# A change to a kernel

A Trainium2 kernel in Tile for eight cores. Each change is traced through the code before it is run; then its result is given, and at the end why.

## The inputs

From the reference program:

~~~python
kernel_name = 'mk_flamingo_gated_d1_seqx_r8_024e00'
~~~

The reference program's inputs, by name, type and shape, before any split over the cores:

~~~text
x: bfloat16 [32, 56, 128]
ctx_1024: bfloat16 [32, 1500, 128]
g_xattn: bfloat16 [1]
g_ffn: bfloat16 [1]
L0_xattn_Wq: bfloat16 [128, 1024]
L0_xattn_Wk: bfloat16 [128, 1024]
L0_xattn_Wv: bfloat16 [128, 1024]
L0_xattn_Wo: bfloat16 [1024, 128]
L0_ffn_gamma1: bfloat16 [128]
L0_ffn_Wq: bfloat16 [128, 128]
L0_ffn_bq: bfloat16 [128]
L0_ffn_Wdown: bfloat16 [128, 64]
L0_ffn_bdown: bfloat16 [64]
L0_ffn_Wup: bfloat16 [64, 256]
L0_ffn_bup: bfloat16 [256]
L0_ffn_Wo: bfloat16 [128, 128]
L0_ffn_bo: bfloat16 [128]
L0_ffn_gamma2: bfloat16 [128]
L0_ffn_Wg: bfloat16 [128, 8]
L0_ffn_bg: bfloat16 [8]
L0_ffn_We: bfloat16 [8, 128, 128]
~~~

## The kernel

This version passes the check below.

~~~python
from concourse import mybir
F32 = mybir.dt.float32
BF = mybir.dt.bfloat16
ACTF = mybir.ActivationFunctionType
ALU = mybir.AluOpType
AX = mybir.AxisListType
def input_shard_spec():
    ax = ("core_a", "core_b", "hbm")
    return {"x": (ax, None, None), "ctx_1024": (ax, None, None)}
def kernel(tc, ins, outs):
    nc = tc.nc
    out = outs[0]
    T = 112
    with (
        tc.sbuf_pool(name="sb", bufs=1) as sb,
        tc.psum_pool(name="ps", bufs=8) as ps,
    ):
        def bank(dt=F32):
            return ps.tile([128, 512 if dt == F32 else 1024], dt, name="bank", tag="bank")
        nc.scalar.preload_act_table_set("natural_log_exp_and_others")
        xs = sb.tile([T, 2, 128], BF, name="xs")
        cx = sb.tile([T, 2, 128], BF, name="cx")
        wq = sb.tile([128, 1024], BF, name="wq")
        wk = sb.tile([128, 1024], BF, name="wk")
        wv = sb.tile([128, 1024], BF, name="wv")
        wo = sb.tile([128, 8, 128], BF, name="wo")
        wdn = sb.tile([128, 64], BF, name="wdn")
        wup = sb.tile([64, 256], BF, name="wup")
        fwq = sb.tile([128, 128], BF, name="fwq")
        fwo = sb.tile([128, 128], BF, name="fwo")
        fwe = sb.tile([128, 8, 128], BF, name="fwe")
        fwg = sb.tile([128, 8], BF, name="fwg")
        gam = sb.tile([128, 2], BF, name="gam")
        bdn = sb.tile([64, 1], BF, name="bdn")
        bq_b = sb.tile([T, 128], BF, name="bq_b")
        bup_b = sb.tile([T, 256], BF, name="bup_b")
        bo_b = sb.tile([T, 128], BF, name="bo_b")
        bg_b = sb.tile([T, 8], BF, name="bg_b")
        gg = sb.tile([T, 2], BF, name="gg")
        nc.sync.dma_start(out=xs[:], in_=ins["x"][:, :, :].flatten().rearrange("(t p d) -> p t d", p=T, d=128))
        for b2 in range(2):
            src = ins["ctx_1024"][:, 0:56, :].rearrange("(t b) s d -> b s t d", b=2)[b2]
            nc.scalar.dma_start(out=cx[b2 * 56:b2 * 56 + 56, :, :], in_=src)
        nc.sync.dma_start(out=wk[:], in_=ins["L0_xattn_Wk"][:, :])
        nc.sync.dma_start(out=wq[:], in_=ins["L0_xattn_Wq"][:, :])
        nc.scalar.dma_start(out=wv[:], in_=ins["L0_xattn_Wv"][:, :])
        nc.sync.dma_start(out=wo[:], in_=ins["L0_xattn_Wo"][:, :].rearrange("(h p) d -> p h d", p=128))
        nc.sync.dma_start(out=wdn[:], in_=ins["L0_ffn_Wdown"][:, :])
        nc.sync.dma_start(out=wup[:], in_=ins["L0_ffn_Wup"][:, :])
        nc.sync.dma_start(out=fwq[:], in_=ins["L0_ffn_Wq"][:, :])
        nc.sync.dma_start(out=fwo[:], in_=ins["L0_ffn_Wo"][:, :])
        nc.sync.dma_start(out=fwe[:], in_=ins["L0_ffn_We"][:, :, :].rearrange("e d f -> d e f"))
        nc.sync.dma_start(out=fwg[:], in_=ins["L0_ffn_Wg"][:, :])
        ident = sb.tile([128, 128], BF, name="ident")
        nc.gpsimd.memset(ident[:], 1.0)
        nc.gpsimd.affine_select(out=ident[:], in_=ident[:], pattern=[[-1, 128]], compare_op=ALU.is_equal,
                                fill=0.0, base=0, channel_multiplier=1)
        ctxT = sb.tile([128, 2, 2, 64], BF, name="ctxT")
        nc.gpsimd.memset(ctxT[:], 0.0)
        mask = sb.tile([128, 8, 64], BF, name="mask")
        nc.gpsimd.memset(mask[:], 0.0)
        for b2 in range(2):
            sl = mask[b2 * 64:b2 * 64 + 64, :, :]
            nc.gpsimd.affine_select(out=sl, in_=sl, pattern=[[0, 8], [-1, 64]], compare_op=ALU.is_ge,
                                    fill=-1.0e9, base=0, channel_multiplier=1)
        blk = sb.tile([128, 2], BF, name="blk")
        nc.gpsimd.memset(blk[:], 0.0)
        nc.gpsimd.memset(blk[0:64, 0:1], 1.0)
        nc.gpsimd.memset(blk[64:128, 1:2], 1.0)
        P = sb.tile([128, 2, 8, 2, 64], BF, name="P")
        nc.gpsimd.memset(P[:, :, :, :, 56:64], 0.0)
        def bcast(dst, name, col=None):
            src = ins[name][:].partition_broadcast(T)
            nc.gpsimd.dma_start(out=dst, in_=src)
        bcast(gg[:, 0:1], "g_xattn")
        nc.gpsimd.dma_start(out=gam[:, 0:1], in_=ins["L0_ffn_gamma1"][:].unsqueeze(1))
        nc.gpsimd.dma_start(out=bdn[:], in_=ins["L0_ffn_bdown"][:].unsqueeze(1))
        bcast(bq_b[:], "L0_ffn_bq")
        bcast(bup_b[:], "L0_ffn_bup")
        bcast(bo_b[:], "L0_ffn_bo")
        nc.gpsimd.dma_start(out=gam[:, 1:2], in_=ins["L0_ffn_gamma2"][:].unsqueeze(1))
        bcast(bg_b[:], "L0_ffn_bg")
        bcast(gg[:, 1:2], "g_ffn")
        def stats(src, name):
            st = sb.tile([T, 6], F32, name="st" + name)
            mv = sb.tile([T, 2], F32, name="mv" + name)
            nc.vector.bn_stats(out=st[:], in_=src)
            nc.vector.bn_aggr(out=mv[:], in_=st[:])
            return mv
        def rsqrt(v, n, name):
            l = sb.tile([T, n], F32, name="ln" + name)
            r = sb.tile([T, n], F32, name="rs" + name)
            nc.scalar.activation(out=l[:], in_=v, func=ACTF.Ln)
            nc.scalar.activation(out=r[:], in_=l[:], func=ACTF.Exp, scale=-0.5)
            return r
        xnT = sb.tile([128, 2, T], BF, name="xnT")
        mv1 = [stats(xs[:, t, :], f"a{t}") for t in range(2)]
        var1 = sb.tile([T, 2], F32, name="var1")
        for t in range(2):
            nc.vector.tensor_scalar(out=var1[:, t:t + 1], in0=mv1[t][:, 1:2], scalar1=1e-5, scalar2=None, op0=ALU.add)
        rs1 = rsqrt(var1[:], 2, "a")
        xn = sb.tile([T, 2, 128], BF, name="xn")
        for t in range(2):
            nc.vector.tensor_scalar(out=xn[:, t, :], in0=xs[:, t, :], scalar1=mv1[t][:, 0:1], scalar2=rs1[:, t:t + 1],
                                    op0=ALU.subtract, op1=ALU.mult)
        cps = bank(BF)
        for t in range(2):
            nc.tensor.transpose(cps[:, t * T:(t + 1) * T], cx[:, t, :], ident[0:T, 0:T])
        nc.vector.tensor_copy(out=ctxT[:, :, :, 0:56], in_=cps[:, 0:224].rearrange("p (t b s) -> p t b s", t=2, b=2))
        xps = bank(BF)
        for t in range(2):
            nc.tensor.transpose(xps[:, t * T:(t + 1) * T], xn[:, t, :], ident[0:T, 0:T])
        nc.vector.tensor_copy(out=xnT[:], in_=xps[:, 0:224].rearrange("p (t s) -> p t s", t=2))
        kT = sb.tile([128, 8, 224], BF, name="kT")
        qT = sb.tile([128, 8, 224], BF, name="qT")
        vsb = sb.tile([128, 4, 512], BF, name="vsb")
        eng = [0]
        def evac(o, i):
            if eng[0] % 2 == 0:
                nc.scalar.copy(out=o, in_=i)
            else:
                nc.vector.tensor_copy(out=o, in_=i)
            eng[0] += 1
        for (w, src, dst) in ((wk, ctxT[:, :, :, 0:56], kT), (wq, xnT[:], qT)):
            for g in range(4):
                pb = bank()
                for j in range(2):
                    hp = 2 * g + j
                    nc.tensor.matmul(pb[:, j * 224:(j + 1) * 224], lhsT=w[:, hp * 128:(hp + 1) * 128], rhs=src,
                                     start=True, stop=True)
                evac(dst[:, 2 * g:2 * g + 2, :], pb[:, 0:448].rearrange("p (j n) -> p j n", j=2))
        sc = {}
        negm = sb.tile([128, 2, 2, 8], BF, name="negm")
        for t in range(2):
            for hh in range(2):
                s = bank()
                sc[t, hh] = s
                nc.tensor.matmul(s[:], lhsT=ident[:], rhs=mask[:], start=True, stop=False, skip_group_check=True)
            for hp in range(8):
                for b2 in range(2):
                    b = 2 * t + b2
                    for hh in range(2):
                        h0 = hh * 64
                        nc.tensor.matmul(
                            sc[t, hh][b2 * 64:b2 * 64 + 56, hp * 64:hp * 64 + 56],
                            lhsT=qT[h0:h0 + 64, hp, b * 56:b * 56 + 56],
                            rhs=kT[h0:h0 + 64, hp, b * 56:b * 56 + 56],
                            start=False, stop=False, skip_group_check=True)
            for hh in range(2):
                sv = sc[t, hh][:].rearrange("p (h k) -> p h k", h=8)
                nc.vector.tensor_reduce(out=negm[:, t, hh, :], in_=sv[:, :, 0:56], axis=AX.X, op=ALU.max, negate=True)
                nc.tensor.matmul(sc[t, hh][:], lhsT=ident[:],
                                 rhs=negm[:, t, hh, :].unsqueeze(2).to_broadcast([128, 8, 64]),
                                 start=False, stop=True, skip_group_check=True)
                nc.scalar.activation(out=P[:, t, :, hh, 0:56], in_=sv[:, :, 0:56], func=ACTF.Exp, scale=0.125)
        wv4 = wv[:].rearrange("p (h j v) -> p h j v", h=8, j=2)
        for b in range(4):
            pb = bank()
            for hh in range(2):
                nc.tensor.matmul(pb[hh * 64:hh * 64 + 64, :], lhsT=ctxT[:, b // 2, b % 2, :], rhs=wv4[:, :, hh, :],
                                 start=True, stop=True)
            evac(vsb[:, b, :], pb[:])
        gamf = sb.tile([128, 2], F32, name="gamf")
        nc.vector.tensor_copy(out=gamf[:], in_=gam[:])
        w3 = sb.tile([128, 384], BF, name="w3")
        b3 = sb.tile([T, 384], F32, name="b3")
        pb = bank(BF)
        nc.tensor.transpose(pb[0:64, 0:128], wdn[:], ident[:])
        wdT = sb.tile([64, 128], BF, name="wdT")
        nc.vector.tensor_copy(out=wdT[:], in_=pb[0:64, 0:128])
        pb = bank()
        nc.tensor.matmul(pb[:, 0:256], lhsT=wdT[:], rhs=wup[:], start=True, stop=True)
        kvv = pb[:, 0:256].rearrange("p (g c d) -> p g c d", g=16, c=2)
        nc.vector.tensor_scalar(out=w3[:, 128:256].rearrange("p (g d) -> p g d", g=16), in0=kvv[:, :, 0, :],
                                scalar1=gamf[:, 0:1], scalar2=None, op0=ALU.mult)
        nc.vector.tensor_scalar(out=w3[:, 256:384].rearrange("p (d g) -> p g d", g=16), in0=kvv[:, :, 1, :],
                                scalar1=gamf[:, 0:1], scalar2=None, op0=ALU.mult)
        nc.vector.tensor_scalar(out=w3[:, 0:128], in0=fwq[:], scalar1=gamf[:, 0:1], scalar2=None, op0=ALU.mult)
        pb = bank()
        nc.tensor.matmul(pb[0:T, 0:256], lhsT=bdn[:].to_broadcast([64, T]), rhs=wup[:], start=True, stop=True)
        bkv = pb[0:T, 0:256].rearrange("p (g c d) -> p g c d", g=16, c=2)
        bup4 = bup_b[:].rearrange("p (g c d) -> p g c d", g=16, c=2)
        nc.vector.tensor_copy(out=b3[:, 0:128], in_=bq_b[:])
        nc.vector.tensor_tensor(out=b3[:, 128:256].rearrange("p (g d) -> p g d", g=16), in0=bkv[:, :, 0, :],
                                in1=bup4[:, :, 0, :], op=ALU.add)
        nc.vector.tensor_tensor(out=b3[:, 256:384].rearrange("p (d g) -> p g d", g=16), in0=bkv[:, :, 1, :],
                                in1=bup4[:, :, 1, :], op=ALU.add)
        weg = sb.tile([128, 1024], BF, name="weg")
        wgg = sb.tile([128, 8], BF, name="wgg")
        nc.vector.tensor_scalar(out=weg[:], in0=fwe[:].rearrange("p e f -> p (e f)"), scalar1=gamf[:, 1:2], scalar2=None, op0=ALU.mult)
        nc.vector.tensor_scalar(out=wgg[:], in0=fwg[:], scalar1=gamf[:, 1:2], scalar2=None, op0=ALU.mult)
        tg = sb.tile([T, 2], F32, name="tg")
        nc.vector.tensor_scalar(out=tg[:], in0=gg[:], scalar1=20.0, scalar2=-20.0, op0=ALU.min, op1=ALU.max)
        nc.scalar.activation(out=tg[:], in_=tg[:], func=ACTF.Exp, scale=2.0)
        nc.vector.tensor_scalar(out=tg[:], in0=tg[:], scalar1=1.0, scalar2=None, op0=ALU.add)
        nc.vector.reciprocal(out=tg[:], in_=tg[:])
        nc.vector.tensor_scalar(out=tg[:], in0=tg[:], scalar1=-2.0, scalar2=1.0, op0=ALU.mult, op1=ALU.add)
        PTs = sb.tile([128, 2, 8, 128], BF, name="PTs")
        rr = sb.tile([128, 2, 16], F32, name="rr")
        on = sb.tile([128, 2, 8, 2, 64], BF, name="on")
        oT = sb.tile([128, 2, 8, T], BF, name="oT")
        x1 = sb.tile([T, 2, 128], F32, name="x1")
        fin = sb.tile([T, 2, 128], BF, name="fin")
        for t in range(2):
            pt = bank(BF)
            for hp in range(8):
                nc.tensor.transpose(pt[:, hp * 128:(hp + 1) * 128], P[:, t, hp, :, :].rearrange("p a b -> p (a b)"), ident[:])
            nc.vector.tensor_copy(out=PTs[:, t, :, :], in_=pt[:].rearrange("p (h n) -> p h n", h=8))
            sm = bank()
            for hp in range(8):
                nc.tensor.matmul(sm[:, hp * 2:hp * 2 + 2], lhsT=PTs[:, t, hp, :], rhs=blk[:], start=True, stop=True)
            nc.vector.reciprocal(out=rr[:, t, :], in_=sm[:, 0:16])
            pv = [bank(), bank()]
            for hp in range(8):
                for b2 in range(2):
                    for hh in range(2):
                        h0 = hh * 64
                        nc.tensor.matmul(
                            pv[hh][b2 * 64:b2 * 64 + 64, hp * 64:hp * 64 + 64],
                            lhsT=PTs[h0:h0 + 56, t, hp, b2 * 64:b2 * 64 + 64],
                            rhs=vsb[h0:h0 + 56, 2 * t + b2, hp * 64:hp * 64 + 64],
                            start=True, stop=True)
            r3 = rr[:, t, :].rearrange("p (h j) -> p h j", j=2)
            for hh in range(2):
                nc.vector.tensor_tensor(out=on[:, t, :, hh, :], in0=pv[hh][:].rearrange("p (h v) -> p h v", h=8),
                                        in1=r3[:, :, hh].unsqueeze(2).to_broadcast([128, 8, 64]), op=ALU.mult)
            ot = bank(BF)
            for hp in range(8):
                nc.tensor.transpose(ot[:, hp * 128:(hp + 1) * 128], on[:, t, hp, :, :].rearrange("p a b -> p (a b)"), ident[:])
            nc.scalar.copy(out=oT[:, t, :, :].rearrange("p h (b s) -> p h b s", b=2),
                           in_=ot[:].rearrange("p (h b s) -> p h b s", h=8, b=2)[:, :, :, 0:56])
            ao = bank()
            for hp in range(8):
                nc.tensor.matmul(ao[0:T, 0:128], lhsT=oT[:, t, hp, :], rhs=wo[:, hp, :], start=(hp == 0), stop=(hp == 7))
            nc.vector.scalar_tensor_tensor(out=x1[:, t, :], in0=ao[0:T, 0:128], scalar=tg[:, 0:1], in1=xs[:, t, :],
                                           op0=ALU.mult, op1=ALU.add)
        for t in range(2):
            mv = stats(x1[:, t, :], f"b{t}")
            v2 = sb.tile([T, 2], F32, name=f"v2{t}")
            xc = sb.tile([T, 128], BF, name=f"xc{t}")
            nc.vector.tensor_scalar(out=xc[:], in0=x1[:, t, :], scalar1=mv[:, 0:1], scalar2=None, op0=ALU.subtract)
            nc.vector.tensor_scalar(out=v2[:, 0:1], in0=mv[:, 1:2], scalar1=1.0 + 1e-6, scalar2=1e-11, op0=ALU.mult, op1=ALU.add)
            nc.vector.tensor_scalar(out=v2[:, 1:2], in0=mv[:, 1:2], scalar1=1e-5, scalar2=None, op0=ALU.add)
            rs = rsqrt(v2[:], 2, f"b{t}")
            h0 = sb.tile([T, 128], F32, name=f"h0{t}")
            h0b = sb.tile([T, 128], F32, name=f"h0b{t}")
            nc.gpsimd.tensor_scalar(out=h0[:], in0=x1[:, t, :], scalar1=mv[:, 0:1], scalar2=None, op0=ALU.subtract)
            nc.gpsimd.tensor_scalar(out=h0[:], in0=h0[:], scalar1=rs[:, 1:2], scalar2=None, op0=ALU.mult)
            nc.gpsimd.tensor_tensor(out=h0b[:], in0=h0[:], in1=bo_b[:], op=ALU.add)
            pb = bank(BF)
            nc.tensor.transpose(pb[:, 0:T], xc[:], ident[0:T, 0:T])
            xcT = sb.tile([128, T], BF, name=f"xcT{t}")
            nc.vector.tensor_copy(out=xcT[:], in_=pb[:, 0:T])
            pq = bank()
            nc.tensor.matmul(pq[0:T, 0:384], lhsT=xcT[:], rhs=w3[:], start=True, stop=True)
            qkv = sb.tile([T, 384], BF, name=f"qkv{t}")
            nc.vector.scalar_tensor_tensor(out=qkv[:, 0:256], in0=pq[0:T, 0:256], scalar=rs[:, 0:1], in1=b3[:, 0:256],
                                           op0=ALU.mult, op1=ALU.add)
            nc.vector.scalar_tensor_tensor(out=qkv[:, 256:384], in0=pq[0:T, 256:384], scalar=rs[:, 0:1], in1=b3[:, 256:384],
                                           op0=ALU.mult, op1=ALU.add)
            pr = sb.tile([T, 16, 16, 8], BF, name=f"pr{t}")
            q4 = qkv[:, 0:128].rearrange("p (h d) -> p h d", h=16).unsqueeze(2).to_broadcast([T, 16, 16, 8])
            k4 = qkv[:, 128:256].rearrange("p (g d) -> p g d", g=16).unsqueeze(1).to_broadcast([T, 16, 16, 8])
            nc.vector.tensor_tensor(out=pr[:], in0=q4, in1=k4, op=ALU.mult)
            at = bank()
            prv = pr[:].rearrange("p h g d -> p (h g) d")
            for d in range(8):
                nc.tensor.matmul(at[0:T, 0:256], lhsT=ident[0:T, 0:T], rhs=prv[:, :, d], start=(d == 0), stop=False,
                                 skip_group_check=True)
            av = at[0:T, 0:256].rearrange("p (h g) -> p h g", h=16)
            nm = sb.tile([T, 16], BF, name=f"nm{t}")
            nc.vector.tensor_reduce(out=nm[:], in_=av, axis=AX.X, op=ALU.max, negate=True)
            nc.tensor.matmul(at[0:T, 0:256], lhsT=ident[0:T, 0:T], rhs=nm[:].unsqueeze(2).to_broadcast([T, 16, 16]),
                             start=False, stop=True, skip_group_check=True)
            p2 = sb.tile([T, 16, 16], BF, name=f"p2{t}")
            nc.scalar.activation(out=p2[:], in_=av, func=ACTF.Exp, scale=float(8.0 ** -0.5))
            p4 = p2[:].unsqueeze(2).to_broadcast([T, 16, 8, 16])
            v4 = qkv[:, 256:384].rearrange("p (d g) -> p d g", d=8).unsqueeze(1).to_broadcast([T, 16, 8, 16])
            pr2 = sb.tile([T, 16, 8, 16], BF, name=f"pr2{t}")
            nc.vector.tensor_tensor(out=pr2[:], in0=p4, in1=v4, op=ALU.mult)
            s2 = sb.tile([T, 16], F32, name=f"s2{t}")
            nc.vector.tensor_reduce(out=s2[:], in_=p2[:], axis=AX.X, op=ALU.add)
            nc.vector.reciprocal(out=s2[:], in_=s2[:])
            ov = bank()
            pr2v = pr2[:].rearrange("p h d g -> p (h d) g")
            for g in range(16):
                nc.tensor.matmul(ov[0:T, 0:128], lhsT=ident[0:T, 0:T], rhs=pr2v[:, :, g], start=(g == 0), stop=(g == 15))
            of = sb.tile([T, 16, 8], BF, name=f"of{t}")
            nc.vector.tensor_tensor(out=of[:], in0=ov[0:T, 0:128].rearrange("p (h d) -> p h d", h=16),
                                    in1=s2[:].unsqueeze(2).to_broadcast([T, 16, 8]), op=ALU.mult)
            pb = bank(BF)
            nc.tensor.transpose(pb[:, 0:T], of[:].rearrange("p h d -> p (h d)"), ident[0:T, 0:T])
            ofT = sb.tile([128, T], BF, name=f"ofT{t}")
            nc.vector.tensor_copy(out=ofT[:], in_=pb[:, 0:T])
            px = bank()
            nc.tensor.matmul(px[0:T, 0:128], lhsT=ofT[:], rhs=fwo[:], start=True, stop=True)
            x2b = sb.tile([T, 128], BF, name=f"x2b{t}")
            x2 = sb.tile([T, 128], F32, name=f"x2{t}")
            nc.vector.tensor_tensor(out=x2b[:], in0=px[0:T, 0:128], in1=h0b[:], op=ALU.add)
            nc.vector.tensor_tensor(out=x2[:], in0=px[0:T, 0:128], in1=h0b[:], op=ALU.add)
            pb = bank(BF)
            nc.tensor.transpose(pb[:, 0:T], x2b[:], ident[0:T, 0:T])
            x2T = sb.tile([128, T], BF, name=f"x2T{t}")
            nc.vector.tensor_copy(out=x2T[:], in_=pb[:, 0:T])
            sq = sb.tile([T, 128], BF, name=f"sq{t}")
            ss = sb.tile([T, 1], F32, name=f"ss{t}")
            nc.scalar.activation(out=sq[:], in_=x2[:], func=ACTF.Square, accum_out=ss[:])
            nc.vector.tensor_scalar(out=ss[:], in0=ss[:], scalar1=1.0 / 128, scalar2=1e-6, op0=ALU.mult, op1=ALU.add)
            r2 = rsqrt(ss[:], 1, f"c{t}")
            rg = sb.tile([T, 1], F32, name=f"rg{t}")
            nc.gpsimd.tensor_tensor(out=rg[:], in0=r2[:], in1=tg[:, 1:2], op=ALU.mult)
            res = sb.tile([T, 128], F32, name=f"res{t}")
            nc.gpsimd.tensor_scalar(out=res[:], in0=x2[:], scalar1=tg[:, 1:2], scalar2=None, op0=ALU.mult)
            nc.gpsimd.tensor_tensor(out=res[:], in0=res[:], in1=x1[:, t, :], op=ALU.add)
            pg = bank()
            nc.tensor.matmul(pg[0:T, 0:8], lhsT=x2T[:], rhs=wgg[:], start=True, stop=True)
            pe = [bank(), bank()]
            for j in range(2):
                nc.tensor.matmul(pe[j][0:T, :], lhsT=x2T[:], rhs=weg[:, j * 512:(j + 1) * 512], start=True, stop=True)
            lg = sb.tile([T, 8], F32, name=f"lg{t}")
            nc.vector.scalar_tensor_tensor(out=lg[:], in0=pg[0:T, 0:8], scalar=r2[:], in1=bg_b[:], op0=ALU.mult, op1=ALU.add)
            gm = sb.tile([T, 1], F32, name=f"gm{t}")
            nc.vector.tensor_reduce(out=gm[:], in_=lg[:], axis=AX.X, op=ALU.max, negate=True)
            ge = sb.tile([T, 8], F32, name=f"ge{t}")
            gs = sb.tile([T, 1], F32, name=f"gs{t}")
            nc.scalar.activation(out=ge[:], in_=lg[:], func=ACTF.Exp, bias=gm[:], accum_out=gs[:])
            nc.vector.reciprocal(out=gs[:], in_=gs[:])
            gw = sb.tile([T, 8], F32, name=f"gw{t}")
            nc.vector.tensor_scalar(out=gw[:], in0=ge[:], scalar1=gs[:], scalar2=rg[:], op0=ALU.mult, op1=ALU.mult)
            em = sb.tile([T, 8, 128], BF, name=f"em{t}")
            nc.vector.tensor_tensor(out=em[:, 0:4, :], in0=pe[0][0:T, :].rearrange("p (e f) -> p e f", e=4),
                                    in1=gw[:, 0:4].unsqueeze(2).to_broadcast([T, 4, 128]), op=ALU.mult)
            for e in range(4, 8):
                nc.scalar.activation(out=em[:, e, :], in_=pe[1][0:T, (e - 4) * 128:(e - 3) * 128], func=ACTF.Copy,
                                     scale=gw[:, e:e + 1])
            pf = bank()
            for e in range(8):
                nc.tensor.matmul(pf[0:T, 0:128], lhsT=ident[0:T, 0:T], rhs=em[:, e, :], start=(e == 0), stop=(e == 7))
            nc.vector.tensor_tensor(out=fin[:, t, :], in0=pf[0:T, 0:128], in1=res[:], op=ALU.add)
        every = sb.tile([T, 8, 2, 128], BF, name="every")
        with tc.collective(replica_groups=[list(range(8))], shared_outs=[every[:]], sems=1) as cc:
            (recv,) = cc.sems
            inc = cc.remote_dma_broadcast_einops(every[:], fin[:], remote_sem=recv, repeat="R p t f -> S p R t f")
            cc.wait_inc(recv, inc, acquire=[every[:]])
        nc.sync.dma_start(out=out[:, :, :].flatten().rearrange("(r t p f) -> p r t f", r=8, t=2, p=T), in_=every[:])
~~~

## The check

Each version is built for the chip and then run in the instruction-level simulator with its race detector on. The run must end, and the outputs must be finite and agree with the reference within bounds. A version can fail by a data race, a semaphore race, a deadlock, NaN or inf, wrong values, a read of memory that it has not written, or a refusal by the build. The simulator fills memory that was never written with NaN and refuses most reads of bytes that still belong to an earlier tile. Tile gives a tile its slot at its first write; tiles of one tag take their slots in the order in which the code first writes them, while other ready work may be reordered; a deadlock over slots is found when the kernel is built. The race detector takes semaphore waits and drains, with what follows from them, as order. Queue order serves between TensorE's matmuls and transposes, except in the row-tile case below; on another engine it does not order a compute instruction's write after an earlier compute instruction's read, whatever the distance. It also counts as data races, when nothing orders them, two engines on one PSUM bank and 32-partition quadrant, reads included; two matmuls from different row tiles of one tiling mode into one bank and quadrant; and two Pool instructions in which different Q7 cores both read or both write the same 16 partitions, the cores being counted from each operand's start partition. A wait on an engine's compute instruction covers its earlier compute instructions. Most reads of SBUF or PSUM bytes last written under another tensor's name are refused, padding included.

## Change 1, to the kernel above

~~~diff
--- before.py
+++ after.py
@@ -37,11 +37,12 @@
         bo_b = sb.tile([T, 128], BF, name="bo_b")
         bg_b = sb.tile([T, 8], BF, name="bg_b")
         gg = sb.tile([T, 2], BF, name="gg")
+        def ctx_src(b2):
+            return ins["ctx_1024"][:, 0:56, :].rearrange("(t b) s d -> b s t d", b=2)[b2]
+        nc.sync.dma_start(out=cx[0:56, :, :], in_=ctx_src(0))
+        nc.scalar.dma_start(out=cx[56:112, :, :], in_=ctx_src(1))
         nc.sync.dma_start(out=xs[:], in_=ins["x"][:, :, :].flatten().rearrange("(t p d) -> p t d", p=T, d=128))
-        for b2 in range(2):
-            src = ins["ctx_1024"][:, 0:56, :].rearrange("(t b) s d -> b s t d", b=2)[b2]
-            nc.scalar.dma_start(out=cx[b2 * 56:b2 * 56 + 56, :, :], in_=src)
-        nc.sync.dma_start(out=wk[:], in_=ins["L0_xattn_Wk"][:, :])
+        nc.scalar.dma_start(out=wk[:], in_=ins["L0_xattn_Wk"][:, :])
         nc.sync.dma_start(out=wq[:], in_=ins["L0_xattn_Wq"][:, :])
         nc.scalar.dma_start(out=wv[:], in_=ins["L0_xattn_Wv"][:, :])
         nc.sync.dma_start(out=wo[:], in_=ins["L0_xattn_Wo"][:, :].rearrange("(h p) d -> p h d", p=128))
@@ -131,7 +132,7 @@
                 evac(dst[:, 2 * g:2 * g + 2, :], pb[:, 0:448].rearrange("p (j n) -> p j n", j=2))
         sc = {}
         negm = sb.tile([128, 2, 2, 8], BF, name="negm")
-        for t in range(2):
+        def scores(t):
             for hh in range(2):
                 s = bank()
                 sc[t, hh] = s
@@ -154,54 +155,56 @@
                                  start=False, stop=True, skip_group_check=True)
                 nc.scalar.activation(out=P[:, t, :, hh, 0:56], in_=sv[:, :, 0:56], func=ACTF.Exp, scale=0.125)
         wv4 = wv[:].rearrange("p (h j v) -> p h j v", h=8, j=2)
-        for b in range(4):
-            pb = bank()
-            for hh in range(2):
-                nc.tensor.matmul(pb[hh * 64:hh * 64 + 64, :], lhsT=ctxT[:, b // 2, b % 2, :], rhs=wv4[:, :, hh, :],
-                                 start=True, stop=True)
-            evac(vsb[:, b, :], pb[:])
-        gamf = sb.tile([128, 2], F32, name="gamf")
-        nc.vector.tensor_copy(out=gamf[:], in_=gam[:])
+        def vproj(t):
+            for b in (2 * t, 2 * t + 1):
+                pb = bank()
+                for hh in range(2):
+                    nc.tensor.matmul(pb[hh * 64:hh * 64 + 64, :], lhsT=ctxT[:, b // 2, b % 2, :], rhs=wv4[:, :, hh, :],
+                                     start=True, stop=True)
+                evac(vsb[:, b, :], pb[:])
         w3 = sb.tile([128, 384], BF, name="w3")
         b3 = sb.tile([T, 384], F32, name="b3")
-        pb = bank(BF)
-        nc.tensor.transpose(pb[0:64, 0:128], wdn[:], ident[:])
-        wdT = sb.tile([64, 128], BF, name="wdT")
-        nc.vector.tensor_copy(out=wdT[:], in_=pb[0:64, 0:128])
-        pb = bank()
-        nc.tensor.matmul(pb[:, 0:256], lhsT=wdT[:], rhs=wup[:], start=True, stop=True)
-        kvv = pb[:, 0:256].rearrange("p (g c d) -> p g c d", g=16, c=2)
-        nc.vector.tensor_scalar(out=w3[:, 128:256].rearrange("p (g d) -> p g d", g=16), in0=kvv[:, :, 0, :],
-                                scalar1=gamf[:, 0:1], scalar2=None, op0=ALU.mult)
-        nc.vector.tensor_scalar(out=w3[:, 256:384].rearrange("p (d g) -> p g d", g=16), in0=kvv[:, :, 1, :],
-                                scalar1=gamf[:, 0:1], scalar2=None, op0=ALU.mult)
-        nc.vector.tensor_scalar(out=w3[:, 0:128], in0=fwq[:], scalar1=gamf[:, 0:1], scalar2=None, op0=ALU.mult)
-        pb = bank()
-        nc.tensor.matmul(pb[0:T, 0:256], lhsT=bdn[:].to_broadcast([64, T]), rhs=wup[:], start=True, stop=True)
-        bkv = pb[0:T, 0:256].rearrange("p (g c d) -> p g c d", g=16, c=2)
-        bup4 = bup_b[:].rearrange("p (g c d) -> p g c d", g=16, c=2)
-        nc.vector.tensor_copy(out=b3[:, 0:128], in_=bq_b[:])
-        nc.vector.tensor_tensor(out=b3[:, 128:256].rearrange("p (g d) -> p g d", g=16), in0=bkv[:, :, 0, :],
-                                in1=bup4[:, :, 0, :], op=ALU.add)
-        nc.vector.tensor_tensor(out=b3[:, 256:384].rearrange("p (d g) -> p g d", g=16), in0=bkv[:, :, 1, :],
-                                in1=bup4[:, :, 1, :], op=ALU.add)
         weg = sb.tile([128, 1024], BF, name="weg")
         wgg = sb.tile([128, 8], BF, name="wgg")
-        nc.vector.tensor_scalar(out=weg[:], in0=fwe[:].rearrange("p e f -> p (e f)"), scalar1=gamf[:, 1:2], scalar2=None, op0=ALU.mult)
-        nc.vector.tensor_scalar(out=wgg[:], in0=fwg[:], scalar1=gamf[:, 1:2], scalar2=None, op0=ALU.mult)
         tg = sb.tile([T, 2], F32, name="tg")
-        nc.vector.tensor_scalar(out=tg[:], in0=gg[:], scalar1=20.0, scalar2=-20.0, op0=ALU.min, op1=ALU.max)
-        nc.scalar.activation(out=tg[:], in_=tg[:], func=ACTF.Exp, scale=2.0)
-        nc.vector.tensor_scalar(out=tg[:], in0=tg[:], scalar1=1.0, scalar2=None, op0=ALU.add)
-        nc.vector.reciprocal(out=tg[:], in_=tg[:])
-        nc.vector.tensor_scalar(out=tg[:], in0=tg[:], scalar1=-2.0, scalar2=1.0, op0=ALU.mult, op1=ALU.add)
+        def prep():
+            gamf = sb.tile([128, 2], F32, name="gamf")
+            nc.vector.tensor_copy(out=gamf[:], in_=gam[:])
+            pb = bank(BF)
+            nc.tensor.transpose(pb[0:64, 0:128], wdn[:], ident[:])
+            wdT = sb.tile([64, 128], BF, name="wdT")
+            nc.vector.tensor_copy(out=wdT[:], in_=pb[0:64, 0:128])
+            pb = bank()
+            nc.tensor.matmul(pb[:, 0:256], lhsT=wdT[:], rhs=wup[:], start=True, stop=True)
+            kvv = pb[:, 0:256].rearrange("p (g c d) -> p g c d", g=16, c=2)
+            nc.vector.tensor_scalar(out=w3[:, 128:256].rearrange("p (g d) -> p g d", g=16), in0=kvv[:, :, 0, :],
+                                    scalar1=gamf[:, 0:1], scalar2=None, op0=ALU.mult)
+            nc.vector.tensor_scalar(out=w3[:, 256:384].rearrange("p (d g) -> p g d", g=16), in0=kvv[:, :, 1, :],
+                                    scalar1=gamf[:, 0:1], scalar2=None, op0=ALU.mult)
+            nc.vector.tensor_scalar(out=w3[:, 0:128], in0=fwq[:], scalar1=gamf[:, 0:1], scalar2=None, op0=ALU.mult)
+            pb = bank()
+            nc.tensor.matmul(pb[0:T, 0:256], lhsT=bdn[:].to_broadcast([64, T]), rhs=wup[:], start=True, stop=True)
+            bkv = pb[0:T, 0:256].rearrange("p (g c d) -> p g c d", g=16, c=2)
+            bup4 = bup_b[:].rearrange("p (g c d) -> p g c d", g=16, c=2)
+            nc.vector.tensor_copy(out=b3[:, 0:128], in_=bq_b[:])
+            nc.vector.tensor_tensor(out=b3[:, 128:256].rearrange("p (g d) -> p g d", g=16), in0=bkv[:, :, 0, :],
+                                    in1=bup4[:, :, 0, :], op=ALU.add)
+            nc.vector.tensor_tensor(out=b3[:, 256:384].rearrange("p (d g) -> p g d", g=16), in0=bkv[:, :, 1, :],
+                                    in1=bup4[:, :, 1, :], op=ALU.add)
+            nc.vector.tensor_scalar(out=weg[:], in0=fwe[:].rearrange("p e f -> p (e f)"), scalar1=gamf[:, 1:2], scalar2=None, op0=ALU.mult)
+            nc.vector.tensor_scalar(out=wgg[:], in0=fwg[:], scalar1=gamf[:, 1:2], scalar2=None, op0=ALU.mult)
+            nc.vector.tensor_scalar(out=tg[:], in0=gg[:], scalar1=20.0, scalar2=-20.0, op0=ALU.min, op1=ALU.max)
+            nc.scalar.activation(out=tg[:], in_=tg[:], func=ACTF.Exp, scale=2.0)
+            nc.vector.tensor_scalar(out=tg[:], in0=tg[:], scalar1=1.0, scalar2=None, op0=ALU.add)
+            nc.vector.reciprocal(out=tg[:], in_=tg[:])
+            nc.vector.tensor_scalar(out=tg[:], in0=tg[:], scalar1=-2.0, scalar2=1.0, op0=ALU.mult, op1=ALU.add)
         PTs = sb.tile([128, 2, 8, 128], BF, name="PTs")
         rr = sb.tile([128, 2, 16], F32, name="rr")
         on = sb.tile([128, 2, 8, 2, 64], BF, name="on")
         oT = sb.tile([128, 2, 8, T], BF, name="oT")
         x1 = sb.tile([T, 2, 128], F32, name="x1")
         fin = sb.tile([T, 2, 128], BF, name="fin")
-        for t in range(2):
+        def attn_out(t):
             pt = bank(BF)
             for hp in range(8):
                 nc.tensor.transpose(pt[:, hp * 128:(hp + 1) * 128], P[:, t, hp, :, :].rearrange("p a b -> p (a b)"), ident[:])
@@ -210,6 +213,7 @@
             for hp in range(8):
                 nc.tensor.matmul(sm[:, hp * 2:hp * 2 + 2], lhsT=PTs[:, t, hp, :], rhs=blk[:], start=True, stop=True)
             nc.vector.reciprocal(out=rr[:, t, :], in_=sm[:, 0:16])
+            yield
             pv = [bank(), bank()]
             for hp in range(8):
                 for b2 in range(2):
@@ -224,17 +228,20 @@
             for hh in range(2):
                 nc.vector.tensor_tensor(out=on[:, t, :, hh, :], in0=pv[hh][:].rearrange("p (h v) -> p h v", h=8),
                                         in1=r3[:, :, hh].unsqueeze(2).to_broadcast([128, 8, 64]), op=ALU.mult)
+            yield
             ot = bank(BF)
             for hp in range(8):
                 nc.tensor.transpose(ot[:, hp * 128:(hp + 1) * 128], on[:, t, hp, :, :].rearrange("p a b -> p (a b)"), ident[:])
             nc.scalar.copy(out=oT[:, t, :, :].rearrange("p h (b s) -> p h b s", b=2),
                            in_=ot[:].rearrange("p (h b s) -> p h b s", h=8, b=2)[:, :, :, 0:56])
+            yield
             ao = bank()
             for hp in range(8):
                 nc.tensor.matmul(ao[0:T, 0:128], lhsT=oT[:, t, hp, :], rhs=wo[:, hp, :], start=(hp == 0), stop=(hp == 7))
             nc.vector.scalar_tensor_tensor(out=x1[:, t, :], in0=ao[0:T, 0:128], scalar=tg[:, 0:1], in1=xs[:, t, :],
                                            op0=ALU.mult, op1=ALU.add)
-        for t in range(2):
+            yield
+        def ffn(t):
             mv = stats(x1[:, t, :], f"b{t}")
             v2 = sb.tile([T, 2], F32, name=f"v2{t}")
             xc = sb.tile([T, 128], BF, name=f"xc{t}")
@@ -251,6 +258,7 @@
             nc.tensor.transpose(pb[:, 0:T], xc[:], ident[0:T, 0:T])
             xcT = sb.tile([128, T], BF, name=f"xcT{t}")
             nc.vector.tensor_copy(out=xcT[:], in_=pb[:, 0:T])
+            yield
             pq = bank()
             nc.tensor.matmul(pq[0:T, 0:384], lhsT=xcT[:], rhs=w3[:], start=True, stop=True)
             qkv = sb.tile([T, 384], BF, name=f"qkv{t}")
@@ -258,22 +266,26 @@
                                            op0=ALU.mult, op1=ALU.add)
             nc.vector.scalar_tensor_tensor(out=qkv[:, 256:384], in0=pq[0:T, 256:384], scalar=rs[:, 0:1], in1=b3[:, 256:384],
                                            op0=ALU.mult, op1=ALU.add)
+            yield
             pr = sb.tile([T, 16, 16, 8], BF, name=f"pr{t}")
             q4 = qkv[:, 0:128].rearrange("p (h d) -> p h d", h=16).unsqueeze(2).to_broadcast([T, 16, 16, 8])
             k4 = qkv[:, 128:256].rearrange("p (g d) -> p g d", g=16).unsqueeze(1).to_broadcast([T, 16, 16, 8])
             nc.vector.tensor_tensor(out=pr[:], in0=q4, in1=k4, op=ALU.mult)
+            yield
             at = bank()
             prv = pr[:].rearrange("p h g d -> p (h g) d")
             for d in range(8):
                 nc.tensor.matmul(at[0:T, 0:256], lhsT=ident[0:T, 0:T], rhs=prv[:, :, d], start=(d == 0), stop=False,
                                  skip_group_check=True)
             av = at[0:T, 0:256].rearrange("p (h g) -> p h g", h=16)
+            yield
             nm = sb.tile([T, 16], BF, name=f"nm{t}")
             nc.vector.tensor_reduce(out=nm[:], in_=av, axis=AX.X, op=ALU.max, negate=True)
             nc.tensor.matmul(at[0:T, 0:256], lhsT=ident[0:T, 0:T], rhs=nm[:].unsqueeze(2).to_broadcast([T, 16, 16]),
                              start=False, stop=True, skip_group_check=True)
             p2 = sb.tile([T, 16, 16], BF, name=f"p2{t}")
             nc.scalar.activation(out=p2[:], in_=av, func=ACTF.Exp, scale=float(8.0 ** -0.5))
+            yield
             p4 = p2[:].unsqueeze(2).to_broadcast([T, 16, 8, 16])
             v4 = qkv[:, 256:384].rearrange("p (d g) -> p d g", d=8).unsqueeze(1).to_broadcast([T, 16, 8, 16])
             pr2 = sb.tile([T, 16, 8, 16], BF, name=f"pr2{t}")
@@ -281,10 +293,12 @@
             s2 = sb.tile([T, 16], F32, name=f"s2{t}")
             nc.vector.tensor_reduce(out=s2[:], in_=p2[:], axis=AX.X, op=ALU.add)
             nc.vector.reciprocal(out=s2[:], in_=s2[:])
+            yield
             ov = bank()
             pr2v = pr2[:].rearrange("p h d g -> p (h d) g")
             for g in range(16):
                 nc.tensor.matmul(ov[0:T, 0:128], lhsT=ident[0:T, 0:T], rhs=pr2v[:, :, g], start=(g == 0), stop=(g == 15))
+            yield
             of = sb.tile([T, 16, 8], BF, name=f"of{t}")
             nc.vector.tensor_tensor(out=of[:], in0=ov[0:T, 0:128].rearrange("p (h d) -> p h d", h=16),
                                     in1=s2[:].unsqueeze(2).to_broadcast([T, 16, 8]), op=ALU.mult)
@@ -292,6 +306,7 @@
             nc.tensor.transpose(pb[:, 0:T], of[:].rearrange("p h d -> p (h d)"), ident[0:T, 0:T])
             ofT = sb.tile([128, T], BF, name=f"ofT{t}")
             nc.vector.tensor_copy(out=ofT[:], in_=pb[:, 0:T])
+            yield
             px = bank()
             nc.tensor.matmul(px[0:T, 0:128], lhsT=ofT[:], rhs=fwo[:], start=True, stop=True)
             x2b = sb.tile([T, 128], BF, name=f"x2b{t}")
@@ -302,6 +317,7 @@
             nc.tensor.transpose(pb[:, 0:T], x2b[:], ident[0:T, 0:T])
             x2T = sb.tile([128, T], BF, name=f"x2T{t}")
             nc.vector.tensor_copy(out=x2T[:], in_=pb[:, 0:T])
+            yield
             sq = sb.tile([T, 128], BF, name=f"sq{t}")
             ss = sb.tile([T, 1], F32, name=f"ss{t}")
             nc.scalar.activation(out=sq[:], in_=x2[:], func=ACTF.Square, accum_out=ss[:])
@@ -312,11 +328,13 @@
             res = sb.tile([T, 128], F32, name=f"res{t}")
             nc.gpsimd.tensor_scalar(out=res[:], in0=x2[:], scalar1=tg[:, 1:2], scalar2=None, op0=ALU.mult)
             nc.gpsimd.tensor_tensor(out=res[:], in0=res[:], in1=x1[:, t, :], op=ALU.add)
+            yield
             pg = bank()
             nc.tensor.matmul(pg[0:T, 0:8], lhsT=x2T[:], rhs=wgg[:], start=True, stop=True)
             pe = [bank(), bank()]
             for j in range(2):
                 nc.tensor.matmul(pe[j][0:T, :], lhsT=x2T[:], rhs=weg[:, j * 512:(j + 1) * 512], start=True, stop=True)
+            yield
             lg = sb.tile([T, 8], F32, name=f"lg{t}")
             nc.vector.scalar_tensor_tensor(out=lg[:], in0=pg[0:T, 0:8], scalar=r2[:], in1=bg_b[:], op0=ALU.mult, op1=ALU.add)
             gm = sb.tile([T, 1], F32, name=f"gm{t}")
@@ -327,16 +345,37 @@
             nc.vector.reciprocal(out=gs[:], in_=gs[:])
             gw = sb.tile([T, 8], F32, name=f"gw{t}")
             nc.vector.tensor_scalar(out=gw[:], in0=ge[:], scalar1=gs[:], scalar2=rg[:], op0=ALU.mult, op1=ALU.mult)
+            yield
             em = sb.tile([T, 8, 128], BF, name=f"em{t}")
             nc.vector.tensor_tensor(out=em[:, 0:4, :], in0=pe[0][0:T, :].rearrange("p (e f) -> p e f", e=4),
                                     in1=gw[:, 0:4].unsqueeze(2).to_broadcast([T, 4, 128]), op=ALU.mult)
             for e in range(4, 8):
                 nc.scalar.activation(out=em[:, e, :], in_=pe[1][0:T, (e - 4) * 128:(e - 3) * 128], func=ACTF.Copy,
                                      scale=gw[:, e:e + 1])
+            yield
             pf = bank()
             for e in range(8):
                 nc.tensor.matmul(pf[0:T, 0:128], lhsT=ident[0:T, 0:T], rhs=em[:, e, :], start=(e == 0), stop=(e == 7))
             nc.vector.tensor_tensor(out=fin[:, t, :], in0=pf[0:T, 0:128], in1=res[:], op=ALU.add)
+        scores(0)
+        vproj(0)
+        scores(1)
+        a0, a1, f0, f1 = attn_out(0), attn_out(1), ffn(0), ffn(1)
+        def run(g, n=1000):
+            for _ in range(n):
+                try:
+                    next(g)
+                except StopIteration:
+                    return
+        run(a0)
+        vproj(1)
+        prep()
+        run(a1, 2)
+        run(f0, 2)
+        run(a1)
+        for _ in range(30):
+            run(f0, 1)
+            run(f1, 1)
         every = sb.tile([T, 8, 2, 128], BF, name="every")
         with tc.collective(replica_groups=[list(range(8))], shared_outs=[every[:]], sems=1) as cc:
             (recv,) = cc.sems
~~~

### Trace

1. The hunks, in order.
 - Loads: the two `cx` loads move ahead of `xs`; the b2=0 half goes to sync, the other half stays on scalar; `wk` moves from sync to scalar. Destinations and shapes are unchanged.
 - `scores(t)` wraps the score loop body (tag "bank", tiles `sc[t, hh]`, `negm`, `P`).
 - `vproj(t)` covers b = 2t, 2t+1 of the old four-trip loop; `prep()` wraps the weight folding; `w3`, `b3`, `weg`, `wgg`, `tg` stay outside, `gamf` and `wdT` move inside.
 - `attn_out(t)` and `ffn(t)` become generators with yields.
 - The driver sets the order: scores(0), vproj(0), scores(1), a0 whole, vproj(1), prep, a1 two parts, f0 two parts, a1 rest, then f0 and f1 alternating.

2. Loads. `cx[0:56, :, :]` with `ctx_src(0)` and `cx[56:112, :, :]` with `ctx_src(1)` equal the old `cx[b2 * 56:b2 * 56 + 56, :, :]`. The view is s, t, d = 56, 2, 128 on both sides. Is the closure's `ins` correct? It is the kernel argument. Each half has its own writer, and the transposes of `cx[:, t, :]` read both; Tile tracks both writes and places the waits. Neither DMA transposes or casts, so sync and scalar are legal issuers. This closes.

3. Names and scopes. `scores` uses `sc`, `negm`, `qT`, `kT`, `mask`, `P`, all bound before the call. `vproj` reads `wv4`, assigned before its definition. In `prep`, `pb` is local; `bup4` and `bkv` are used only there. Does anything outside read `gamf`, `wdT` or `kvv`? `ffn` reads `w3`, `b3`, `wgg`, `weg`, `tg`, `bo_b`, `bg_b`; none of the local names. In `ffn`, `h0` is a local tile, while `h0 = hh * 64` in `attn_out` is local to that generator, so neither shadows the other. `rsqrt` and `stats` receive names "b0", "b1", "c0", "c1", all distinct. `evac` changes a list element, so no nonlocal is needed.

4. Read before write. Which code writes `tg` before `attn_out` reads `tg[:, 0:1]`?
 The driver has `run(a0)` with n=1000, which drains a0 to StopIteration. The last segment of a0 therefore issues
 `nc.vector.scalar_tensor_tensor(out=x1[:, t, :], in0=ao[0:T, 0:128], scalar=tg[:, 0:1], in1=xs[:, t, :], ...)`
 and only afterwards come `vproj(1)` and `prep()`. The first write of `tg` is inside `prep`: `nc.vector.tensor_scalar(out=tg[:], in0=gg[:], ...)`. In the old code that block stood before the attention loop. Now the read of `tg` for t=0 is traced when no instruction has written `tg`.

5. Can something else fill `tg`? The tile is created by `tg = sb.tile([T, 2], F32, name="tg")` outside `prep`; that call writes nothing, and a tile gets its slot at its first write. The `bcast` DMAs write `gg`, a different tile. No memset of `tg` exists. Could the scheduler move prep's write ahead of a0's read? Tile tracks dependencies in traced order: the read precedes the write, so the edge is write-after-read and holds the write behind the read. Thus the read sees bytes nobody has written, on every schedule. Generators do not delay it: `next(g)` runs each segment to its yield, and five calls exhaust a0 (four yields, then the end).

6. Is this caught first at build or in the run? The tile has no slot at its first access, a read. Either the build rejects a read of an unplaced tile, or the simulator meets NaN in memory never written; both are the same fault, a read of memory not written. If the NaN passed through instead, x1[:, 0, :] would be NaN and reach `fin`. The printed lines settle the fault but not the message.

7. Other reads of data from `prep` and `vproj`. a0 for t=0 reads `vsb[h0:h0 + 56, 2 * t + b2, ...]`, b = 0, 1, written by vproj(0): fine. a1 reads b = 2, 3 from vproj(1), issued before it. f0's first segment needs `x1[:, 0, :]`, traced by a0. Its second needs `w3` and `b3`, from `prep` before it. `run(a1)` finishes before f1 starts, so `x1[:, 1, :]` is written before `stats(x1[:, 1, :], "b1")`. `P[:, 1]` comes from scores(1), before a1. The only early read is `tg`, at t=0.

8. PSUM banks. Eight slots of one tag. Does any interleaving hold too many? In the alternating part f0 is two segments ahead of f1. Tiles open across yields are `at`, `ov`, `pg` and the two of `pe`. With f0 holding `pg`, `pe[0]`, `pe[1]`, f1 holds at most `ov` or a transient tile: about five of eight. During a1's first two segments, `pt`, `sm`, `pv` come to four tiles, with readers issued in the same segments. No trip needs a ninth live tile whose release depends on a later allocation, since every reader is traced before eight further first writes. In `scores`, two tiles are open at once.

9. Loop count. ffn has 14 yields, so 15 segments; f0 has consumed two, and 30 rounds exhaust both. `fin[:, 0, :]` and `fin[:, 1, :]` are both written before the broadcast.

10. Cross-core lines are unchanged: one `recv`, one `wait_inc` acquiring `every`. `Exp`, `Ln` and the operands keep their engines; the moves add no new operand form.

11. Weighing. Banks, names, segment counts and `vsb` order close. The order `run(a0)` before `prep()` leaves `tg[:, 0:1]` read by a0's last segment ahead of its only writers, on every schedule. The forecast is a read of never-written memory, ahead of any later NaN in the output.

Verdict before the run: it reads memory that it has not written, or goes out of bounds (chance of passing: 3 in 100).

### Result

The version read memory that it had not written, or went out of bounds.

~~~text
concourse.bass_interp.WorkerFailure: Worker process crashed during simulation: 1 (exit code 1), 2 (exit code 1), 3 (exit code 1), 4 (exit code 1), 5 (exit code 1), 6 (exit code 1), 7 (exit code 1), 8 (exit code 1)
Worker 1 raised RuntimeError: Attempt to read data for sbuf tensor tg_228 (id: 47) accessed memory that's uninitialized
(The other workers' errors are in this exception's `raised`, and on stderr.)
~~~

## Trying a fix

Step 4 found this fault. The message's `tg_228` is the tile `tg`, whose first writer is in `prep()`; a0's fourth segment reads `tg[:, 0:1]` ahead of it. Tracing only three segments of a0 before `vproj(1)` and `prep()` supplies the write and keeps the new interleaving.

~~~diff
--- before.py
+++ after.py
@@ -368,7 +368,8 @@
                 except StopIteration:
                     return
-        run(a0)
+        run(a0, 3)
         vproj(1)
         prep()
+        run(a0)
         run(a1, 2)
         run(f0, 2)
~~~

The fourth segment of a0, with `ao` and the read of `tg[:, 0:1]`, now follows every write of `tg`. The first three segments use no product of `prep()`, and they close `pt`, `sm`, both `pv` and `ot` before the pause, so no bank stays held across it. `x1[:, 0, :]` is still written before f0 starts. What remains is a second fault in the interleaved part that the first one hid; the counts there leave room. Chance of passing: 93 in 100.

The patched version passed the check.

The pass bears out that the fourth segment of a0 had to follow the writes of `tg`; the patched version was not run on a chip. The patch cures the fault. It gives up tracing a0's last segment before `vproj(1)` and `prep()`, and keeps the rest of the change. The code shows another place to mend: the five `tg` lines could leave `prep()` and be traced before `run(a0)`.

## Why change 1 failed

The rule that decides is the check's refusal of a read of memory not written; Tile orders accesses as traced, so a later write cannot feed an earlier read. Before the change the five `tg` lines stood in straight-line code ahead of the attention loop.

A chip would be harmed as well (not run): by the code, the attention term added to `xs` in `x1[:, 0, :]` would be scaled by whatever those SBUF bytes held, and that flows into `fin`.

The trace in hindsight. The forecast of the trace was right. Step 4 decided it, by placing the drained a0 ahead of `prep()`, and step 5 showed that nothing else fills `tg` and that the later write cannot move ahead.

Step 9 is false: "ffn has 14 yields, so 15 segments". The diff's added yields in `ffn` number 13 (after `xcT`, `qkv`, `pr`, the `at` products, `p2`, `s2`, `ov`, `ofT`, `x2T`, `res`, `pe`, `gw`, `em`), so 14 segments; 30 rounds still exhaust both. Step 8 misnames what f1 holds while f0 holds `pg` and the two of `pe`: f0 is then past segment 11 and f1 in segment 9, which uses `px` and a `pb`, and `ov` was read in segment 8. The total of five of eight banks stands.

Step 6 left open whether the build or the run would object. The result settles it: the workers raised the error during simulation. The patched version shows no second fault behind the first in the interleaved part.

To carry over. When straight-line setup is moved into a function called from a driver, list each tile that function writes and check that its first reader in the driver's call order comes after those writes. Count a generator's reads in each segment that the driver runs before the call.
